# A change to a kernel

A Trainium2 kernel in raw Bass. Each change is traced through the code before it is run; then its result is given, and at the end why.

## The inputs

From the reference program:

~~~python
kernel_name = 'mk_decoder_preln_d2_seqx_r8_04e0b0'
~~~

The reference program's inputs, by name, type and shape:

~~~text
x: float32 [1, 1024, 128]
ctx_768: float32 [1, 6404, 96]
mask_BxS2_bf1: bool [1, 6404]
L0_attn_qkv_w: float32 [384, 128]
L0_attn_q_norm_w: float32 [128]
L0_attn_k_norm_w: float32 [128]
L0_attn_lr_proj_w: float32 [12, 128]
L0_attn_lr_proj_b: float32 [12]
L0_attn_w0: float32 [4, 64, 32]
L0_attn_w1: float32 [4, 32, 64]
L0_attn_w2: float32 [4, 64, 32]
L0_xattn_Wq: float32 [128, 128]
L0_xattn_bq: float32 [128]
L0_xattn_Wk: float32 [96, 128]
L0_xattn_bk: float32 [128]
L0_xattn_Wv: float32 [96, 128]
L0_xattn_bv: float32 [128]
L0_xattn_Wo: float32 [128, 128]
L0_xattn_bo: float32 [128]
L0_ffn_router_w: float32 [160, 128]
L0_ffn_expert_bias: float32 [160]
L0_ffn_w_gate: float32 [160, 64, 128]
L0_ffn_w_down: float32 [160, 128, 64]
L0_ffn_w_gate_shared: float32 [64, 128]
L0_ffn_w_down_shared: float32 [128, 64]
L1_attn_in_proj_w: float32 [128, 512]
L1_attn_conv_w: float32 [256, 4]
L1_attn_conv_b: float32 [256]
L1_attn_x_proj_w: float32 [256, 40]
L1_attn_dt_proj_w: float32 [8, 256]
L1_attn_dt_proj_b: float32 [256]
L1_attn_A_log: float32 [256, 16]
L1_attn_D: float32 [256]
L1_attn_out_proj_w: float32 [256, 128]
L1_attn_ln_g: float32 [128]
L1_attn_ln_b: float32 [128]
L1_xattn_g_norm: float32 [128]
L1_xattn_Wq: float32 [128, 512]
L1_xattn_Wkv: float32 [96, 1024]
L1_xattn_null_kv: float32 [2, 64]
L1_xattn_q_scale: float32 [64]
L1_xattn_k_scale: float32 [64]
L1_xattn_Wo: float32 [512, 128]
L1_xattn_g_out: float32 [128]
L1_ffn_router_gate: float32 [8, 128]
L1_ffn_w_gate: float32 [8, 512, 128]
L1_ffn_router_up: float32 [8, 128]
L1_ffn_w_up: float32 [8, 512, 128]
L1_ffn_router_down: float32 [8, 512]
L1_ffn_w_down: float32 [8, 128, 512]
~~~

## The kernel

This version passes the check below. Parts that the changes do not touch are left out, as marked.

~~~python
import numpy as np
import concourse.bass as bass
from concourse import mybir
from contextlib import ExitStack
P = 128
TOKENS = 1024
TILES = TOKENS // P
D = 128
F32 = mybir.dt.float32
BF16 = mybir.dt.bfloat16
FP16 = mybir.dt.float16
U8 = mybir.dt.uint8
# ... lines 13 to 15 left out
AX = mybir.AxisListType
class Steps:
    def __init__(self, engine, semaphore):
        self.engine, self.semaphore, self.count, self.turn = engine, semaphore, 0, 0
# ... lines 20 to 22 left out
        self.turn, self.count = 0, self.count - counted + turns * per_turn
# ... lines 24 to 30 left out
        ins = nc.vector.bn_stats(stats[:, t, :], x[:, t, :])
    step(ins)
    for t in range(TILES):
        ins = nc.vector.bn_aggr(moments[:, t, :], stats[:, t, :])
# ... lines 35 to 38 left out
        ins = nc.vector.tensor_scalar(out[:, t, :], x[:, t, :], moments[:, t, 0:1], rstd[:, t:t + 1],
                                      ALU.subtract, ALU.mult)
    return ins
H0 = 8
Q_PARTS = (0, 0, 0, 1, 1, 2)
K_PARTS = (0, 1, 2, 0, 1, 0)
ROWS0 = 16 * len(Q_PARTS)
KV = 6404
KVT = 52
KVP = KVT * P
CTX = 96
NULL_TILE, NULL_ROW = KV // P, KV % P
def context_stage(nc, k, d):
    with ExitStack() as ctx:
        sb = lambda name, shape, dt=F32: ctx.enter_context(nc.sbuf_tensor("p_" + name, shape, dt))
        ps = lambda name, shape: ctx.enter_context(nc.psum_tensor("p_" + name, shape, F32))
        sem = lambda name: k.semaphore("p_" + name)
# ... lines 56 to 63 left out
        zeros = sb("zeros", [P, 256])
# ... lines 65 to 75 left out
        psT = ps("T", [P, 4, 256])
        psK0, psV0 = ps("K0", [P, 512]), ps("V0", [P, 2, 256])
        ident = k.ident
        load, consts, dve = sem("load"), sem("consts"), sem("dve")
# ... lines 80 to 92 left out
        def turns(engine, body):
            with engine.Fori(0, TURNS - 1) as u:
                body(u, False)
            body(TURNS - 1, True)
        with nc.Block() as block:
# ... lines 98 to 225 left out
            def _(e):
# ... lines 227 to 283 left out
                turns(e, body)
NH, DH, DHID, CHUNK = 4, 32, 64, 256
CHUNKS = TOKENS // CHUNK
BASE_LR_INV = float(np.log(np.expm1(0.001)))
# ... lines 288 to 293 stand in the diff
        ps = lambda name, shape: ctx.enter_context(nc.psum_tensor("a_" + name, shape, F32))
        sem = lambda name: k.semaphore("a_" + name)
        keys0_loaded = sem("keys0_loaded")
        x, ident = k.x, k.ident
# ... lines 298 to 341 left out
        X = sb("X", [P, 3, DHID])
# ... lines 343 to 345 left out
        M = sb("M", [P, 3, P])
# ... lines 347 to 356 left out
        consts = sem("consts")
        dve, act = sem("dve"), sem("act")
        to_pow, from_pow = sem("to_pow"), sem("from_pow")
# ... lines 360 to 370 left out
        s_X, s_XT0 = sem("X"), sem("XT0")
# ... lines 372 to 375 left out
        with nc.Block() as block:
            @block.sync
            def _(sp):
                sp.dma_start(qkv_w[:], d.qkv_w).then_inc(load, 16)
                sp.dma_start(norm_w[:], d.qk_norm_w.partition_broadcast(P)).then_inc(load, 16)
                sp.dma_start(lr_b[:], d.lr_b.partition_broadcast(P)).then_inc(load, 16)
                sp.dma_start(fast[:], d.fast).then_inc(load, 16)
# ... lines 383 to 392 stand in the diff
                nc.gpsimd.memset(half[:], 0.5).then_inc(consts, 1)
                pool.wait_ge(consts, 2)
                powers = [(rstd[:], var[:], mhalf[:, 0:8]), (rms[:], ms[:], mhalf[:])]
                powers += [(gr[:], gn[:], half[:])] * (CHUNKS - 1)
# ... lines 397 to 406 stand in the diff
                for j in range(2):
                    e.wait_ge(s_tr, j + 1)
                    nc.scalar.activation(xnT[:, 512 * j:512 * j + 512], B[j][:], ACT.Copy).then_inc(s_xT, 1)
                for t in range(TILES):
                    e.wait_ge(s_proj, t + 1)
                    nc.scalar.activation(qkv[:, t, :], B[t][:, 0:396], ACT.Copy).then_inc(s_evac, 1)
# ... lines 413 to 418 left out
                nc.scalar.activation(le[:], la[:], ACT.Exp).then_inc(s_exp, 1)
# ... lines 420 to 425 left out
                for j in range(6):
                    e.wait_ge(s_tr3, j + 1)
                    dst = (qT, kT, vT)[j // 2]
                    nc.scalar.activation(dst[:, 512 * (j % 2):512 * (j % 2) + 512], B[j][:],
                                         ACT.Copy).then_inc(s_T3, 1)
# ... lines 431 to 685 left out
HALF = TOKENS // 2
TILES_IN_TURN = 4
def banks_in_turn(n):
    bank = [i % 3 if i < n - 1 or i % 3 else 1 for i in range(n)]
    return [(bank[i], next(b for b in range(1, n) if bank[(i - b) % n] == bank[i])) for i in range(n)]
MAX_BANKS = banks_in_turn(16)
KEY_TURNS = KVT // TILES_IN_TURN
def xattn0_stage(nc, k, d):
    with ExitStack() as ctx:
        sb = lambda name, shape, dt=F32: ctx.enter_context(nc.sbuf_tensor("x_" + name, shape, dt))
        ps = lambda name, shape: ctx.enter_context(nc.psum_tensor("x_" + name, shape, F32))
# ... lines 697 to 703 stand in the diff
        sum_rows = sb("sum_rows", [P, P])
# ... lines 705 to 707 left out
        qf, qr = sb("qf", [P, TOKENS]), sb("qr", [P, TOKENS])
# ... lines 709 to 743 stand in the diff
                for dst, src in ((wq[:], d.x0_wq), (bq[:], d.x0_bq), (wo[:], d.x0_wo),
                                 (bo[:], d.x0_bo.partition_broadcast(P)), (sum_rows[:], d.sum_rows)):
                    sp.dma_start(dst, src).then_inc(load, 16)
# ... lines 747 to 779 stand in the diff
                e.wait_ge(s_q, 2)
                nc.scalar.activation(qf[:], psE[:, 2:4, :].rearrange("p a b -> p (a b)"), ACT.Identity, bias=bq4[:],
# ... lines 782 to 810 stand in the diff
                e.wait_ge(s_xn, 1)
                for j in range(2):
                    for t in range(4):
                        ins = T.transpose(psE[:, j, P * t:P * t + P], xn[:, 4 * j + t, :], ident[:])
                    ins.then_inc(s_tr, 1)
                e.wait_ge(load, 16 * LOADS)
                for j in range(2):
# ... lines 818 to 905 stand in the diff
                e.wait_ge(from_pow, 1)
# ... lines 907 to 910 left out
                step(V.tensor_tensor(qr[:], qf[:], q_parts[:, 0, :], ALU.subtract))
# ... lines 912 to 943 stand in the diff
GROUPS = EXPERTS // 32
PAIRS_IN_TURN = 4
TURNS_IN_GROUP = 16 // PAIRS_IN_TURN
def moe0_stage(nc, k, d):
    with ExitStack() as ctx:
        sb = lambda name, shape, dt=F32: ctx.enter_context(nc.sbuf_tensor("f_" + name, shape, dt))
        sem = lambda name: k.semaphore("f_" + name)
        B = [ctx.enter_context(nc.psum_tensor(f"f_b{i}", [P, 512], F32)) for i in range(8)]
        x, ident = k.x, k.ident
# ... lines 953 to 959 left out
        logits, probs = sb("logits", [P, TILES, EXPERTS]), sb("probs", [P, TILES, EXPERTS])
# ... lines 961 to 965 left out
        zero = sb("zero", [1, 512])
        weights = sb("weights", [P, PAIRS_IN_TURN, 256])
# ... lines 968 to 972 left out
        load, dve, consts = sem("load"), sem("dve"), sem("consts")
        to_pow, from_pow, s_xn, s_tr, s_xT = sem("to_pow"), sem("from_pow"), sem("xn"), sem("tr"), sem("xT")
        s_logits, s_biased, s_probs = sem("logits"), sem("biased"), sem("probs")
# ... lines 976 to 984 left out
        def turns(engine, body):
            with engine.Fori(0, PAIRS // PAIRS_IN_TURN) as c:
                body(c, c * (2 * PAIRS_IN_TURN))
# ... lines 988 to 996 left out
                def body(c, n):
                    for s in range(PAIRS_IN_TURN):
                        sp.wait_ge(down_mm, n + (2 * s + 2 + DOWN0))
                        sp.dma_start(weights[:, s, :],
                                     d.f0_w[bass.ds(c * PAIRS_IN_TURN + (s + PAIRS_IN_TURN), 1)]
                                     .rearrange("a p n -> p (a n)")).then_inc(w_loaded[s], 16)
# ... lines 1003 to 1031 left out
                def body(c, n):
                    for i in range(2 * PAIRS_IN_TURN):
                        e.wait_ge(gate_mm, n + (i + 1))
                        e.wait_ge(hidden_done, n + (i - 1 + HID0))
                        nc.scalar.activation(act_out[:, i % 2, :], gate_ps[i % 2][:], ACT.Silu).then_inc(silu_done, 1)
# ... lines 1037 to 1085 left out
                def body(c, n):
                    for i in range(2 * PAIRS_IN_TURN):
                        nxt = i + 1
                        open_item(nxt // 2 % PAIRS_IN_TURN, nxt % 2, c * PAIRS_IN_TURN + nxt // 2, n + nxt,
                                  c * 16 + (16 if nxt < 2 * PAIRS_IN_TURN else 32))
                        close_item(i // 2, i % 2, n + i)
# ... lines 1092 to 1139 left out
                def body(c, n):
                    for i in range(2 * PAIRS_IN_TURN):
                        e.wait_ge(silu_done, n + (i + 1 + SILU0))
                        e.wait_ge(comb_mm, n + (i + 1))
                        e.wait_ge(down_mm, n + (i - 1 + DOWN0))
                        V.tensor_tensor(hidden[:, i % 2, :], act_out[:, i % 2, :], comb_ps[i % 2][:], ALU.mult)\
                            .then_inc(hidden_done, 1)
# ... lines 1147 to 1155 left out
def mamba_stage(nc, k, d):
    with ExitStack() as ctx:
        sb = lambda name, shape, dt=F32: ctx.enter_context(nc.sbuf_tensor("ssm_" + name, shape, dt))
        sem = lambda name: k.semaphore("ssm_" + name)
        B = [ctx.enter_context(nc.psum_tensor(f"m_b{i}", [P, TOKENS], F32)) for i in range(4)]
        x, ident = k.x, k.ident
# ... lines 1162 to 1183 left out
        zero = sb("zero", [1, 512])
# ... lines 1185 to 1190 left out
        with nc.Block() as block:
# ... lines 1192 to 1211 left out
                    nc.gpsimd.tensor_tensor(rstd[:], var[:], mhalf[:], ALU.pow).then_inc(S["from_pow"], 1)
# ... lines 1213 to 1314 left out
            def _(e):
# ... lines 1316 to 1365 left out
                with e.Fori(0, STATES) as n:
# ... lines 1367 to 1375 left out
                    for j in range(CH):
                        e.wait_ge(S["scanned"], 2 * n + (j + 1 + SCAN0))
                        e.wait_ge(S["y_mm"], 2 * n + (j - 1 + Y0))
# ... lines 1379 to 1386 left out
                xs = x[:].rearrange("p t f -> p (t f)")
                V.tensor_tensor(xs, xs, B[0][:], ALU.add).then_inc(S["added"], 1)
# ... lines 1389 to 1393 left out
M_PARTS = 2
MAX_BANKS1 = banks_in_turn(8)
def stable_norm(nc, step, x, out, top, stats, moments, var, rstd, to_pow, wait_pow):
    V = nc.vector
    step(V.tensor_reduce(top[:, 0, :], x[:], AX.X, ALU.max))
    step(V.reciprocal(top[:, 1, :], top[:, 0, :]))
    step(V.tensor_tensor(out[:], x[:], top[:, 1, :].unsqueeze(2).to_broadcast([P, TILES, D]), ALU.mult))
# ... lines 1401 to 1406 stand in the diff
        sb = lambda name, shape, dt=F32: ctx.enter_context(nc.sbuf_tensor("y_" + name, shape, dt))
        ps = lambda name, shape: ctx.enter_context(nc.psum_tensor("y_" + name, shape, F32))
        sem = lambda name: k.semaphore("y_" + name)
        x, ident = k.x, k.ident
        ROWS2 = DH1 + M_PARTS
        ks1 = sb("ks1", [P, 2, 2 * KVP], FP16)
# ... lines 1413 to 1416 left out
        probs = sb("probs", [P, TILES_IN_TURN, 2 * 512])
# ... lines 1418 to 1420 left out
        wq, wo = sb("wq", [P, INNER1]), sb("wo", [P, 4, D])
# ... lines 1422 to 1430 left out
        values = sb("values", [P, TILES_IN_TURN, P])
        zero, ones = sb("zero", [P, 512], BF16), sb("ones", [P, DH1])
        maxima = sb("maxima", [P, 2, 4, KEY_TURNS])
        running = sb("running", [P, 2, 2, 256], BF16)
        copied = xl[:].rearrange("p t f -> p (t f)").bitcast(BF16).rearrange("p (s n) -> p s n", s=2)
        copied_halves = sb("copied_halves", [P, 2, 2, 256], BF16)
        mneg, mres = sb("mneg", [P, 8]), sb("mres", [P, 8])
        mpart, mpf = sb("mpart", [P, M_PARTS, 8], FP16), sb("mpf", [P, M_PARTS, 8])
        mrow = sb("mrow", [8 * M_PARTS, P], FP16)
        o_sb, recip = xnT[:, 0:512], xnT[:, 512:1024]
        ysum = sb("ysum", [P, TILES, D])
        psE = ps("E", [P, 4, 512])
        psO = [ps(f"O{i}", [P, 512]) for i in range(2)]
        psM = ps("M", [P, 2, 512])
# ... lines 1445 to 1450 left out
        v_loaded = [sem(f"v_loaded{s}") for s in range(2)]
        LOADS = 7
        UNITS = 8
        LEAD = 2
        PRE = KEY_TURNS + LEAD
        KEYS_AT = (80, 80 * 7, 80 + 80 * 7, 160 * 7)
        PV0, MAX0, SUM0, RUN0 = 4, 1, 2, 2
        def turns(engine, body, first, last):
            for c in range(first):
                body(c)
            with engine.Fori(first, KEY_TURNS - last) as c:
                body(c)
            for c in range(KEY_TURNS - last, KEY_TURNS):
                body(c)
# ... lines 1465 to 1532 left out
                    G.tensor_tensor(rstd[:], var[:], mhalf[:], ALU.pow).then_inc(S["from_pow"], 1)
# ... lines 1534 to 1567 left out
                def put_maxima_in_rows(u):
                    e.wait_ge(S["m_tr"], u + 1)
                    if u:
                        e.wait_ge(S["m_placed"], 16 * M_PARTS * u)
                    A(mrow[:], psO[u % 2][0:8 * M_PARTS, 0:P], ACT.Copy).then_inc(S["m_row"], 1)
# ... lines 1573 to 1577 left out
                e.sem_inc(S["pre_copied"], 2)
# ... lines 1579 to 1595 left out
                    def copy_output(u):
                        e.wait_ge(S["o_mm"], u + 1)
                        if u:
                            e.wait_ge(S["y_mm"], u)
                        A(o_sb, psO[u % 2][:], ACT.Copy).then_inc(S["o_copied"], 1)
# ... lines 1601 to 1627 left out
                def maximum(u, c, qt, out, done):
                    q0 = P * qt
                    for j in range(2):
                        r = slice(DH1 * j, DH1 * j + DH1)
                        ins = T.matmul(out[:, j, :], qa[r, u, j, q0:q0 + P],
                                       ks1[r, u // 2 % 2, c * 512 + KVP * j:c * 512 + KVP * j + 512], start=True, stop=True)
                    ins.then_inc(done, 1)
# ... lines 1635 to 1645 left out
                def scores(u, tile, slot, n):
                    if n >= 2:
                        e.wait_ge(S["exped"], n - 1)
                    for j in range(2):
                        keys = slice(tile * P + KVP * j, tile * P + KVP * j + P)
                        T.matmul(psE[:, 2 * slot + j, :], ks1[:, u // 2 % 2, keys], qa[:, u, j, :], start=True, stop=False)
                        ins = T.matmul(psE[:, 2 * slot + j, :], ks2[:, u // 2 % 2, keys], qb[:, u, j, :],
                                       start=False, stop=True)
                    ins.then_inc(S["scored"], 1)
# ... lines 1655 to 1663 left out
                def place_maxima(u):
                    e.wait_ge(S["m_ready"], u + 1)
                    if u >= 2:
                        e.wait_ge(S["y_done"], u - 1)
                    T.transpose(psO[u % 2][0:8 * M_PARTS, 0:P], mpf[:].rearrange("p a b -> p (a b)"), ident[:])\
                        .then_inc(S["m_tr"], 1)
                def zeros(u, start):
                    for j in range(2):
                        ins = T.matmul(psO[u % 2][DH1 * j:DH1 * j + DH1, :], zero[:, 0:DH1], zero[:], start=start,
                                       stop=not start, skip_group_check=True)
                    return ins
# ... lines 1675 to 1684 left out
                def project(u):
                    e.wait_ge(S["on_done"], u + 1)
                    for t in range(4):
                        ins = T.matmul(psO[u % 2][:, P * t:P * t + P], o_sb[:, P * t:P * t + P], wo[:, u // 2, :],
                                       start=True, stop=True)
                    ins.then_inc(S["y_mm"], 1)
# ... lines 1691 to 1769 left out
                def take(u, c, qt, number, scores=psM[:]):
                    e.wait_ge(S["max_mm"], number + 1)
                    if u:
                        e.wait_ge(S["m_ready"], u)
                    V.tensor_reduce(maxima[:, :, qt, bass.ds(c, 1)], scores, AX.X, ALU.max).then_inc(S["max_done"], 1)
# ... lines 1775 to 1796 left out
                    V.tensor_copy(mpf[:], mpart[:]).then_inc(S["m_ready"], 1)
                def invert(u, part):
                    e.wait_ge(S["s_mm"], u + 1)
                    cols = slice(P * part, P * part + P)
                    V.reciprocal(recip[:, cols], psO[u % 2][:, cols]).then_inc(S["inverted"], 1)
                def normalise(u):
                    e.wait_ge(S["inverted"], 4 * (u + 1))
                    V.tensor_tensor(o_sb, o_sb, recip, ALU.mult).then_inc(S["on_done"], 1)
                def add_output(u):
                    e.wait_ge(S["y_mm"], u + 1)
                    ys = ysum[:, 4 * (u % 2):4 * (u % 2) + 4, :].rearrange("p t f -> p (t f)")
                    if u < 2:
                        V.tensor_copy(ys, psO[u % 2][:]).then_inc(S["y_done"], 1)
                    else:
                        e.wait_ge(S["y_done"], u - 1)
                        V.tensor_tensor(ys, ys, psO[u % 2][:], ALU.add).then_inc(S["y_done"], 1)
# ... lines 1813 to 1862 left out
def moe1_stage(nc, k, d):
    with ExitStack() as ctx:
        sb = lambda name, shape, dt=F32: ctx.enter_context(nc.sbuf_tensor("g_" + name, shape, dt))
        sem = lambda name: k.semaphore("g_" + name)
        B = [ctx.enter_context(nc.psum_tensor(f"g_b{i}", [P, 512], F32)) for i in range(8)]
        x, ident = k.x, k.ident
# ... lines 1869 to 1913 left out
        with nc.Block() as block:
# ... lines 1915 to 1923 left out
                nc.gpsimd.tensor_tensor(rstd[:], var[:], mhalf[:], ALU.pow).then_inc(S["from_pow"], 1)
# ... lines 1925 to 2012 left out
            def _(e):
# ... lines 2014 to 2016 left out
                e.sem_inc(S["y_done"], Y0)
# ... lines 2018 to 2038 left out
                def body(t, first, last):
# ... lines 2040 to 2056 left out
                    if not first:
                        e.wait_ge(S["down_mm"], t)
                        xt = x[:].rearrange("p t f -> p (t f)")[:, bass.ds((t - 1) * D, D)]
                        for ex in range(E1):
# ... lines 2061 to 2066 left out
                            else:
                                ins.then_inc(S["y_done"], 1)
                                e.wait_ge(S["y_done"], t + Y0)
# ... lines 2070 to 2079 left out
class Kernel:
    def __init__(self, nc, stack):
        self.nc = nc
        self.x = stack.enter_context(nc.sbuf_tensor("x", [P, TILES, D], F32))
        self.ident = stack.enter_context(nc.sbuf_tensor("ident_sb", [P, P], F32))
        self.mhalf = stack.enter_context(nc.sbuf_tensor("mhalf", [P, TILES], F32))
        self.keys0 = None
        self.stage, self.held = None, []
    def semaphore(self, name):
        held = self.stage.enter_context(self.nc.semaphore(name))
        self.held.append(held)
        return held
    def run(self, stage, d):
        with ExitStack() as self.stage:
            stage(self.nc, self, d)
            with self.nc.Block() as block:
                @block.gpsimd
                def _(e):
                    for held in self.held:
                        e.sem_clear(held)
        self.held = []
def decoder(nc, d):
# ... lines 2102 to 2108 stand in the diff
            k.run(stage, d)
        stored = stack.enter_context(nc.semaphore("stored"))
        with nc.Block() as block:
            @block.sync
            def _(sp):
                sp.dma_start(d.out[0].rearrange("(t p) f -> p t f", p=P), k.x[:]).then_inc(stored, 16)
                sp.wait_ge(stored, 16)
def layout(w):
# ... lines 2117 to 2142 left out
    mask = np.zeros((2, KVP), bool)
    mask[:, :KV] = w["mask_BxS2_bf1"][0]
    mask[1, KV] = True
# ... lines 2146 to 2151 stand in the diff
    a["x0_wo"] = wo.reshape(2, P, P).transpose(1, 0, 2)
    a["sum_rows"] = np.zeros((P, P), f32)
    for j in range(4):
        a["sum_rows"][32 * j + 16, 32 * j:32 * j + 32] = 1
# ... lines 2156 to 2167 left out
    for to, name in (("m_out_proj", "out_proj_w"), ("m_conv_w", "conv_w"), ("m_conv_b", "conv_b"),
                     ("m_x_proj", "x_proj_w"), ("m_dt_b", "dt_proj_b"), ("m_a_log", "A_log"), ("m_d", "D")):
# ... lines 2170 to 2201 left out
~~~

## The check

Each version is built for the chip and then run in the instruction-level simulator with its race detector on. The run must end, and the outputs must be finite and agree with the reference within bounds. A version can fail by a data race, a semaphore race, a deadlock, NaN or inf, wrong values, a read of memory that it has not written, or a refusal by the build. The simulator fills memory that was never written with NaN and refuses most reads of bytes that still belong to an earlier tile.

## Change 1, to the kernel above

~~~diff
--- before.py
+++ after.py
@@ -288,6 +288,8 @@
 NS_COEFFS = ((4.0848, -6.8946, 2.927), (3.9505, -6.3029, 2.6377), (3.7418, -5.5913, 2.3037),
              (2.8769, -3.1427, 1.2046), (2.8366, -3.0525, 1.2012))
 ROUNDS = len(NS_COEFFS)
+K_ROWS = ((0, 0), (16, 0), (32, 1), (48, 2), (64, 0), (80, 0), (96, 1))
+M_ROW0 = 112
 def ttt_stage(nc, k, d):
     with ExitStack() as ctx:
         sb = lambda name, shape, dt=F32: ctx.enter_context(nc.sbuf_tensor("a_" + name, shape, dt))
@@ -383,10 +385,12 @@
                 sp.dma_start(fast_bd[:], d.fast_bd).then_inc(load, 16)
                 sp.dma_start(w1t_bd[:], d.w1t_bd).then_inc(load, 16)
                 sp.dma_start(block_mask[:], d.block_mask).then_inc(load, 16)
-                for b, part in enumerate(K_PARTS):
-                    sp.dma_start(k.keys0[16 * b:16 * b + 16, :, :],
+                for r, part in K_ROWS:
+                    sp.dma_start(k.keys0[r:r + 16, :, :],
                                  d.k0_dram[:, part, :].rearrange("(h f) n -> f h n", f=16)).then_inc(keys0_loaded, 16)
-                sp.wait_ge(keys0_loaded, 16 * len(K_PARTS))
+                for h in range(H0):
+                    sp.dma_start(k.keys0[M_ROW0:P, h, :], d.key_ones).then_inc(keys0_loaded, 16)
+                sp.wait_ge(keys0_loaded, 16 * (len(K_ROWS) + H0))
             @block.gpsimd
             def _(pool):
                 nc.gpsimd.memset(mhalf[:], -0.5).then_inc(consts, 1)
@@ -397,10 +401,6 @@
                 for n, (out, base, exponent) in enumerate(powers):
                     pool.wait_ge(to_pow, n + 1)
                     nc.gpsimd.tensor_tensor(out, base, exponent, ALU.pow).then_inc(from_pow, 1)
-                    if n == 2:
-                        pool.wait_ge(from_pow, 3)
-                        nc.gpsimd.memset(k.keys0[ROWS0:ROWS0 + 3, :, :], 1.0).then_inc(consts, 1)
-                        pool.wait_ge(consts, 3)
             @block.scalar
             def _(e):
                 step = Steps(e, act)
@@ -697,7 +697,8 @@
         sem = lambda name: k.semaphore("x_" + name)
         x, ident = k.x, k.ident
         ks = k.keys0
-        qs = sb("qs", [ROWS0 + 3, 4, 4, HALF], BF16)
+        qs = sb("qs", [P, 4, 4, HALF], BF16)
+        qm = sb("qm", [P, 4, 2, HALF], BF16)
         wq, bq, bq4 = sb("wq", [P, P]), sb("bq", [P, 1]), sb("bq4", [P, 1])
         wo = sb("wo", [P, 2, P])
         bo = sb("bo", [P, P])
@@ -709,35 +710,61 @@
         q_parts = sb("q_parts", [P, 3, TOKENS], BF16)
         probs = sb("probs", [P, 2, 4, 512])
         values = sb("values", [P, TILES_IN_TURN, P])
-        zero = sb("zero", [P, 512])
-        maxima = sb("maxima", [P, 16, KEY_TURNS])
+        running = probs[:].rearrange("p a b n -> p (a b n)").bitcast(BF16)[:, 0:6 * 2 * CHUNK0]\
+            .rearrange("p (i j n) -> p i j n", i=6, j=2)
+        copied = sb("copied", [P, 2, 2, CHUNK0], BF16)
+        maxima = sb("maxima", [P, 4, 4, CHUNKS0 + 1])
         mneg, mres = sb("mneg", [P, 16]), sb("mres", [P, 16])
         mpart = sb("mpart", [P, 3, 16], BF16)
         mpf = sb("mpf", [P, 3, 16])
         mrow = sb("mrow", [48, P], BF16)
-        o_sb, recip, on = sb("o_sb", [P, 512]), sb("recip", [P, 512]), sb("on", [P, 512])
+        o_sb, on = sb("o_sb", [P, 512]), sb("on", [P, 512])
+        sums, recip = sb("sums", [P, 512]), sb("recip", [P, 512])
         psE = ps("E", [P, 4, 512])
         psO = ps("O", [P, 512])
         psM = [ps(f"M{i}", [P, 512]) for i in range(3)]
-        psX = psM[2]
         q_first = sem("q_first")
         load, consts, dve = sem("load"), sem("consts"), sem("dve")
         to_pow, from_pow = sem("to_pow"), sem("from_pow")
         s_xn, s_tr, s_xT, s_q, s_qf = sem("xn"), sem("tr"), sem("xT"), sem("q"), sem("qf")
         q_split, q_dram, q_stack = sem("q_split"), sem("q_dram"), sem("q_stack")
         v_loaded = [sem(f"v_loaded{s}") for s in range(2)]
+        pre_mm, pre_copied, pre_merged = sem("pre_mm"), sem("pre_copied"), sem("pre_merged")
         scored, exped, pv = sem("scored"), sem("exped"), sem("pv")
         max_mm, max_done = sem("max_mm"), sem("max_done")
         m_ready, m_tr, m_row, m_placed = sem("m_ready"), sem("m_tr"), sem("m_row"), sem("m_placed")
-        o_mm, o_copied, s_mm, on_done, y_mm, y_done = [sem(n) for n in ("o_mm", "o_copied", "s_mm", "on_done",
-                                                                       "y_mm", "y_done")]
+        o_copied, s_mm, s_copied, inverted, on_done, y_mm, y_done = [
+            sem(n) for n in ("o_copied", "s_mm", "s_copied", "inverted", "on_done", "y_mm", "y_done")]
         LOADS = 5
         UNITS = 4
-        EXP0, PV0, MAX0 = 2, 4, 5
-        def turns(engine, body):
-            with engine.Fori(0, KEY_TURNS - 1) as c:
-                body(c, False)
-            body(KEY_TURNS - 1, True)
+        PAIRS = 8 * CHUNKS0
+        EARLY = PAIRS // 4
+        LEAD = 12
+        PLACE_AT, SUMS_AT, OUTPUT_AT = 46, 2, 20
+        INVERT_AT = (4, 8, 10, 12)
+        def kinds_in_tile(u, t):
+            if u == UNITS - 1:
+                return {SUMS_AT: ["sums"], OUTPUT_AT: ["output"]}.get(t, [])
+            kinds = ["max"] * (3 if t in ((12, 24, 36) if u == 0 else (6, 14, 28, 36, 41)) else 2)
+            if t == PLACE_AT:
+                kinds[-1] = "place"
+            if u and t == SUMS_AT:
+                kinds[-1] = "sums"
+            if u and t == OUTPUT_AT:
+                kinds[-1] = "output"
+            return kinds
+        in_tile = {}
+        entry, pair = EARLY + LEAD + 1, PAIRS + LEAD
+        for u in range(UNITS):
+            for t in range(TILES0):
+                for kind in kinds_in_tile(u, t):
+                    if kind == "max" and pair == UNITS * PAIRS:
+                        continue
+                    in_tile.setdefault((u, t), []).append((kind, entry, pair // PAIRS, pair % PAIRS))
+                    entry, pair = entry + 1, pair + (kind == "max")
+        LAST_ENTRY = entry
+        def pair_place(pair):
+            return pair // 8, pair // 4 % 2, pair % 4
         with nc.Block() as block:
             @block.sync
             def _(sp):
@@ -747,33 +774,50 @@
                 sp.wait_ge(q_split, 1)
                 sp.dma_start(d.q0_dram, q_parts[:]).then_inc(q_dram, 16)
                 sp.wait_ge(q_dram, 16)
+                sp.wait_ge(consts, 2)
                 for u in range(UNITS):
                     hg, qh = u // 2, u % 2
-                    for b, part in enumerate(Q_PARTS):
-                        sp.dma_start(qs[16 * b:16 * b + 16, u, :, :],
-                                     d.q0_dram[64 * hg:64 * hg + 64, part, HALF * qh:HALF * qh + HALF]
-                                     .rearrange("(h f) n -> f h n", f=16)).then_inc(q_stack if u else q_first, 16)
+                    src = lambda part: d.q0_dram[64 * hg:64 * hg + 64, part, HALF * qh:HALF * qh + HALF]\
+                        .rearrange("(h f) n -> f h n", f=16)
+                    odd = lambda part: d.q0_dram[64 * hg:64 * hg + 64, part, HALF * qh:HALF * qh + HALF]\
+                        .rearrange("(h two f) n -> two f h n", f=16, two=2)[1]
+                    for b, part in enumerate(QM_PARTS):
+                        r = 64 + 16 * b
+                        sp.dma_start(qm[r:r + 16, u, :, :], odd(part)).then_inc(q_stack if u else q_first, 16)
+                    for r, part in QS_ROWS:
+                        sp.dma_start(qs[r:r + 16, u, :, :], src(part)).then_inc(q_stack if u else q_first, 16)
                 for u in range(UNITS):
                     hg = u // 2
                     sp.wait_ge(m_row, u + 1)
                     for part in range(3):
-                        r = ROWS0 + part
+                        r = M_ROW0 + part
                         sp.dma_start(qs[r:r + 1, u, :, :],
                                      mrow[16 * part:16 * part + 16, :]).then_inc(m_placed, 16)
-                    def body(c, last):
-                        for i in range(0, TILES_IN_TURN, 2):
-                            sp.wait_ge(pv, c * TILES_IN_TURN + (KVT * u + i - 2 + PV0))
-                            sp.dma_start(values[:, i:i + 2, :], d.v0_dram[:, bass.ds(c * TILES_IN_TURN + i, 2),
-                                                                          P * hg:P * hg + P]).then_inc(v_loaded[i // 2], 16)
-                    turns(sp, body)
+                    for t in range(0, TILES0, 2):
+                        g, n = LOADS_IN_UNIT * u + t // 2, min(2, TILES0 - t)
+                        before = g - 2
+                        if before >= 0:
+                            sp.wait_ge(pv, TILES0 * (before // LOADS_IN_UNIT)
+                                       + min(2 * (before % LOADS_IN_UNIT) + 2, TILES0))
+                        i = 2 * (g % 2)
+                        sp.dma_start(values[:, i:i + n, :], d.v0_dram[:, t:t + n, P * hg:P * hg + P])\
+                            .then_inc(v_loaded[g % 2], 16)
             @block.gpsimd
             def _(e):
-                nc.gpsimd.memset(zero[:], 0.0).then_inc(consts, 1)
                 e.wait_ge(to_pow, 1)
                 nc.gpsimd.tensor_tensor(rstd[:], var[:], mhalf[:], ALU.pow).then_inc(from_pow, 1)
+                e.wait_ge(from_pow, 1)
+                for n, (cleared, value) in enumerate(((qm[64:P, :, :, :], 0.0), (qs[64:P, :, :, :], 0.0),
+                                                      (running, LOWEST), (maxima[:], LOWEST))):
+                    nc.gpsimd.memset(cleared, value).then_inc(consts, 1)
+                    e.wait_ge(consts, n + 1)
+                for u in range(UNITS):
+                    e.wait_ge(inverted, 4 * (u + 1))
+                    if u:
+                        e.wait_ge(y_mm, u)
+                    nc.gpsimd.tensor_tensor(on[:], o_sb[:], recip[:], ALU.mult).then_inc(on_done, 1)
             @block.scalar
             def _(e):
-                e.sem_inc(exped, EXP0)
                 for j in range(2):
                     e.wait_ge(s_tr, j + 1)
                     nc.scalar.activation(xnT[:, 512 * j:512 * j + 512], psE[:, j, :], ACT.Copy).then_inc(s_xT, 1)
@@ -782,29 +826,50 @@
                                      scale=0.25)
                 nc.scalar.activation(q_parts[:, 0, :], psE[:, 2:4, :].rearrange("p a b -> p (a b)"), ACT.Identity,
                                      bias=bq4[:], scale=0.25).then_inc(s_qf, 1)
-                def put_maxima_in_rows(u):
+                def put_maxima_in_rows(u, entry):
                     e.wait_ge(m_tr, u + 1)
                     if u:
                         e.wait_ge(m_placed, 48 * u)
-                    nc.scalar.activation(mrow[:], psM[0][0:48, 0:P], ACT.Copy).then_inc(m_row, 1)
-                put_maxima_in_rows(0)
-                for u in range(UNITS):
-                    def body(c, last):
-                        for i in range(TILES_IN_TURN):
-                            n = c * TILES_IN_TURN + (KVT * u + i)
-                            for g in range(2):
-                                e.wait_ge(scored, 2 * n + (g + 1))
-                                if g == 0:
-                                    e.wait_ge(pv, n + (PV0 - 1))
-                                nc.scalar.activation(probs[:, i % 2, 2 * g:2 * g + 2, :], psE[:, 2 * g:2 * g + 2, :],
-                                                     ACT.Exp).then_inc(exped, 1)
-                    turns(e, body)
-                    e.wait_ge(o_mm, u + 1)
+                    nc.scalar.activation(mrow[:], psM[2 * entry % 3][0:48, 0:P], ACT.Copy).then_inc(m_row, 1)
+                def copy_output(u):
+                    e.wait_ge(pv, TILES0 * (u + 1))
                     if u:
                         e.wait_ge(on_done, u)
                     nc.scalar.activation(o_sb[:], psO[:], ACT.Copy).then_inc(o_copied, 1)
-                    if u + 1 < UNITS:
-                        put_maxima_in_rows(u + 1)
+                def copy_sums(u, entry):
+                    e.wait_ge(s_mm, u + 1)
+                    if u:
+                        e.wait_ge(inverted, 4 * u)
+                    nc.scalar.activation(sums[:], psM[2 * entry % 3][:], ACT.Copy).then_inc(s_copied, 1)
+                for n in range(3 * EARLY):
+                    e.wait_ge(pre_mm, 2 * n + 2)
+                    if n >= 2:
+                        e.wait_ge(pre_merged, n - 1)
+                    nc.scalar.activation(copied[:, n % 2, :, :], psE[:, 2 * (n % 2):2 * (n % 2) + 2, 0:CHUNK0],
+                                         ACT.Copy).then_inc(pre_copied, 1)
+                put_maxima_in_rows(0, EARLY + 1)
+                def weights(u, t, g):
+                    n = TILES0 * u + t
+                    e.wait_ge(scored, 2 * n + (g + 1))
+                    if g == 0 and n >= 2:
+                        e.wait_ge(pv, n - 1)
+                    if n < 2:
+                        e.wait_ge(m_ready, 1)
+                    nc.scalar.activation(probs[:, n % 2, 2 * g:2 * g + 2, :], psE[:, 2 * g:2 * g + 2, :],
+                                         ACT.Exp).then_inc(exped, 1)
+                for u in range(UNITS):
+                    for t in range(TILES0):
+                        weights(u, t, 0)
+                        if u and t == 0:
+                            copy_output(u - 1)
+                        weights(u, t, 1)
+                        for kind, entry, _, _ in in_tile.get((u, t - 1), ()):
+                            if kind == "place":
+                                put_maxima_in_rows(u + 1, entry)
+                            if kind == "sums":
+                                copy_sums(u - 1, entry)
+                copy_output(UNITS - 1)
+                copy_sums(UNITS - 1, LAST_ENTRY)
             @block.tensor
             def _(e):
                 T = nc.tensor
@@ -818,88 +883,103 @@
                     e.wait_ge(s_xT, j + 1)
                     T.matmul(psE[:, 2 + j, :], wq[:], xnT[:, 512 * j:512 * j + 512], start=True, stop=True)\
                         .then_inc(s_q, 1)
-                e.wait_ge(q_first, 16 * len(Q_PARTS))
+                e.wait_ge(q_first, 16 * (len(QM_PARTS) + len(QS_ROWS)))
                 e.wait_ge(s_qf, 1)
-                def maximum(u, c, i):
-                    j, q0 = i // 4, P * (i % 4)
-                    bank, back = MAX_BANKS[i]
-                    e.wait_ge(max_done, c * 16 + (16 * KEY_TURNS * u + i - back + 1 + MAX0))
-                    T.matmul(psM[bank][:], qs[0:ROWS0, u, j, q0:q0 + P],
-                             ks[0:ROWS0, 4 * (u // 2) + j, bass.ds(c * 512, 512)], start=True, stop=True).then_inc(max_mm, 1)
-                def scores(u, tile, n, g):
-                    e.wait_ge(exped, 2 * n + (g - 1 + EXP0))
+                def maximum(u, pair, banks, done):
+                    c, h, qt = pair_place(pair)
+                    for j in range(2):
+                        r = slice(64 * j, 64 * j + 64)
+                        q = qm[r, u, h, P * qt:P * qt + P] if j else qs[r, u, 2 * h, P * qt:P * qt + P]
+                        T.matmul(banks[j], q, ks[r, 4 * (u // 2) + 2 * h + j, CHUNK0 * c:CHUNK0 * c + CHUNK0],
+                                 start=True, stop=True).then_inc(done, 1)
+                def free_banks(entry):
+                    e.wait_ge(max_done, max(2 * entry - 1, 0))
+                    return psM[2 * entry % 3], psM[(2 * entry + 1) % 3]
+                def next_maximum(u, pair, entry):
+                    maximum(u, pair, [bank[:, 0:CHUNK0] for bank in free_banks(entry)], max_mm)
+                def scores(u, t, g):
+                    n = TILES0 * u + t
+                    if n:
+                        e.wait_ge(exped, 2 * n + g - 1)
                     for j in (2 * g, 2 * g + 1):
-                        ins = T.matmul(psE[:, j, :], ks[:, 4 * (u // 2) + j, bass.ds(tile * P, P)],
-                                       qs[:, u, j, :], start=True, stop=True)
+                        ins = T.matmul(psE[:, j, :], ks[:, 4 * (u // 2) + j, P * t:P * t + P], qs[:, u, j, :],
+                                       start=True, stop=True)
                     ins.then_inc(scored, 1)
-                def weigh(u, c, n, i):
-                    e.wait_ge(exped, 2 * n + (2 + EXP0))
-                    if i % 2 == 0:
-                        e.wait_ge(v_loaded[i // 2], 16 * c + 16 * (KEY_TURNS * u + 1))
+                def weigh(u, t):
+                    n, g = TILES0 * u + t, LOADS_IN_UNIT * u + t // 2
+                    e.wait_ge(exped, 2 * n + 2)
+                    if t % 2 == 0:
+                        e.wait_ge(v_loaded[g % 2], 16 * (g // 2 + 1))
+                    if u and t == 0:
+                        e.wait_ge(o_copied, u)
+                    i = 2 * (g % 2) + t % 2
                     for j in range(4):
                         ins = T.matmul(psO[32 * j:32 * j + 32, :], values[:, i, 32 * j:32 * j + 32],
-                                       probs[:, i % 2, j, :], start=False, stop=False, skip_group_check=True)
+                                       probs[:, n % 2, j, :], start=(t == 0), stop=(t == TILES0 - 1),
+                                       skip_group_check=True)
                     ins.then_inc(pv, 1)
-                def place_maxima(u):
+                def place_maxima(u, entry):
                     e.wait_ge(m_ready, u + 1)
-                    T.transpose(psM[0][0:48, 0:P], mpf[:].rearrange("p a b -> p (a b)"), ident[:]).then_inc(m_tr, 1)
-                with e.Fori(0, KEY_TURNS) as c:
-                    for i in range(16):
-                        maximum(0, c, i)
-                place_maxima(0)
-                e.wait_ge(q_stack, 16 * (UNITS - 1) * len(Q_PARTS))
-                e.wait_ge(consts, 1)
-                def start(u):
-                    e.wait_ge(m_placed, 48 * (u + 1))
-                    if u:
-                        e.wait_ge(o_copied, u)
-                    for j in range(4):
-                        T.matmul(psO[32 * j:32 * j + 32, :], zero[:, 0:32], zero[:], start=True, stop=False,
-                                 skip_group_check=True)
-                    for g in range(2):
-                        scores(u, 0, KVT * u, g)
-                start(0)
-                for u in range(UNITS):
-                    nxt = u + 1
-                    def body(c, last):
-                        for i in range(TILES_IN_TURN):
-                            n = c * TILES_IN_TURN + (KVT * u + i)
-                            more = not (last and i == TILES_IN_TURN - 1)
-                            if more:
-                                scores(u, c * TILES_IN_TURN + (i + 1), n + 1, 0)
-                            if nxt < UNITS:
-                                maximum(nxt, c, 4 * i)
-                            if more:
-                                scores(u, c * TILES_IN_TURN + (i + 1), n + 1, 1)
-                            if nxt < UNITS:
-                                maximum(nxt, c, 4 * i + 1)
-                                maximum(nxt, c, 4 * i + 2)
-                            weigh(u, c, n, i)
-                            if nxt < UNITS:
-                                maximum(nxt, c, 4 * i + 3)
-                    turns(e, body)
-                    for j in range(4):
-                        ins = T.matmul(psO[32 * j:32 * j + 32, :], zero[:, 0:32], zero[:], start=False, stop=True,
-                                       skip_group_check=True)
-                    ins.then_inc(o_mm, 1)
+                    T.transpose(free_banks(entry)[0][0:48, 0:P], mpf[:].rearrange("p a b -> p (a b)"), ident[:])\
+                        .then_inc(m_tr, 1)
+                def sum_up(u, entry):
                     e.wait_ge(o_copied, u + 1)
-                    e.wait_ge(max_done, 16 * KEY_TURNS * min(nxt + 1, UNITS) + MAX0)
-                    T.matmul(psX[:], sum_rows[:], o_sb[:], start=True, stop=True).then_inc(s_mm, 1)
-                    if nxt < UNITS:
-                        place_maxima(nxt)
-                        start(nxt)
+                    T.matmul(free_banks(entry)[0][:], sum_rows[:], o_sb[:], start=True, stop=True).then_inc(s_mm, 1)
+                def project(u, entry):
                     e.wait_ge(on_done, u + 1)
+                    bank = free_banks(entry)[0]
                     for t in range(4):
-                        ins = T.matmul(psX[:, P * t:P * t + P], on[:, P * t:P * t + P], wo[:, u // 2, :],
+                        ins = T.matmul(bank[:, P * t:P * t + P], on[:, P * t:P * t + P], wo[:, u // 2, :],
                                        start=True, stop=True)
                     ins.then_inc(y_mm, 1)
-                    e.wait_ge(y_done, u + 1)
+                def use_banks(u, kind, entry, pair_unit, pair):
+                    if kind == "max":
+                        next_maximum(pair_unit, pair, entry)
+                    elif kind == "place":
+                        place_maxima(u + 1, entry)
+                    elif kind == "sums":
+                        sum_up(u - 1, entry)
+                    else:
+                        project(u - 1, entry)
+                for p in range(PAIRS):
+                    if p % 4 == 3:
+                        next_maximum(0, p, p // 4)
+                    else:
+                        n = 3 * (p // 4) + p % 4
+                        if n >= 2:
+                            e.wait_ge(pre_copied, n - 1)
+                        maximum(0, p, [psE[:, 2 * (n % 2) + j, 0:CHUNK0] for j in range(2)], pre_mm)
+                e.wait_ge(q_stack, 16 * (UNITS - 1) * (len(QM_PARTS) + len(QS_ROWS)))
+                next_maximum(1, 0, EARLY)
+                place_maxima(0, EARLY + 1)
+                for p in range(1, LEAD):
+                    next_maximum(1, p, EARLY + 1 + p)
+                e.wait_ge(pre_copied, 3 * EARLY)
+                e.wait_ge(m_placed, 48)
+                for g in range(2):
+                    scores(0, 0, g)
+                for u in range(UNITS):
+                    for t in range(TILES0):
+                        nu, nt = (u, t + 1) if t + 1 < TILES0 else (u + 1, 0)
+                        uses = list(in_tile.get((u, t), ()))
+                        if nu < UNITS:
+                            if nt == 0:
+                                e.wait_ge(m_placed, 48 * (nu + 1))
+                            scores(nu, nt, 0)
+                            if len(uses) == 3:
+                                use_banks(u, *uses.pop(0))
+                            scores(nu, nt, 1)
+                        if len(uses) == 2:
+                            use_banks(u, *uses.pop(0))
+                        weigh(u, t)
+                        if uses:
+                            use_banks(u, *uses.pop(0))
+                sum_up(UNITS - 1, LAST_ENTRY)
+                project(UNITS - 1, LAST_ENTRY + 1)
             @block.vector
             def _(e):
                 V = nc.vector
                 step = Steps(e, dve)
-                e.sem_inc(pv, PV0)
-                e.sem_inc(max_done, MAX0)
                 norm_statistics(nc, step, x, stats, moments, 1e-5, var[:]).then_inc(to_pow, 1)
                 e.wait_ge(load, 16 * LOADS)
                 V.tensor_scalar(bq4[:], bq[:], 0.25, None, ALU.mult)
@@ -912,32 +992,94 @@
                 step(V.tensor_copy(q_parts[:, 1, :], qr[:]))
                 step(V.tensor_tensor(qf[:], qr[:], q_parts[:, 1, :], ALU.subtract))
                 V.tensor_copy(q_parts[:, 2, :], qf[:]).then_inc(q_split, 1)
-                def finish(u):
-                    qh = u % 2
-                    e.wait_ge(s_mm, u + 1)
-                    step(V.reciprocal(recip[:], psX[:]))
-                    V.tensor_tensor(on[:], o_sb[:], recip[:], ALU.mult).then_inc(on_done, 1)
-                    e.wait_ge(y_mm, u + 1)
-                    xs = x[:, 4 * qh:4 * qh + 4, :].rearrange("p t f -> p (t f)")
-                    V.tensor_tensor(xs, xs, psX[:], ALU.add).then_inc(y_done, 1)
-                for u in range(UNITS):
-                    with e.Fori(0, KEY_TURNS) as c:
-                        for i in range(16):
-                            n = c * 16 + (16 * KEY_TURNS * u + i)
-                            e.wait_ge(max_mm, n + 1)
-                            V.tensor_reduce(maxima[:, i, bass.ds(c, 1)], psM[MAX_BANKS[i][0]][:], AX.X, ALU.max)\
-                                .then_inc(max_done, 1)
-                    e.wait_ge(max_done, 16 * KEY_TURNS * (u + 1) + MAX0)
-                    step(V.tensor_reduce(mneg[:], maxima[:], AX.X, ALU.max, negate=True))
+                taken = [0]
+                def take(u, pair, entry):
+                    c, h, qt = pair_place(pair)
+                    for j in range(2):
+                        taken[0] += 1
+                        e.wait_ge(max_mm, taken[0])
+                        V.tensor_reduce(maxima[:, 2 * h + j, qt, c:c + 1], psM[(2 * entry + j) % 3][:, 0:CHUNK0], AX.X,
+                                        ALU.max).then_inc(max_done, 1)
+                    if pair == PAIRS - 1:
+                        e.wait_ge(max_done, 2 * entry + 2)
+                        give_maxima(u)
+                def merge(n, pair):
+                    c, h, qt = pair_place(pair)
+                    e.wait_ge(pre_copied, n + 1)
+                    if n >= 6:
+                        e.wait_ge(pre_merged, n - 5)
+                    mine = running[:, 3 * h + qt, :, :]
+                    V.tensor_tensor(mine, mine, copied[:, n % 2, :, :], ALU.max).then_inc(pre_merged, 1)
+                def end_running():
+                    e.wait_ge(pre_merged, 3 * EARLY)
+                    width = CHUNK0
+                    while width > 62:
+                        width //= 2
+                        step(V.tensor_tensor(running[:, :, :, 0:width], running[:, :, :, 0:width],
+                                             running[:, :, :, width:2 * width], ALU.max))
+                    for h in range(2):
+                        ins = V.tensor_reduce(maxima[:, 2 * h:2 * h + 2, 0:3, CHUNKS0].rearrange("p j q -> p q j"),
+                                              running[:, 3 * h:3 * h + 3, :, 0:width], AX.X, ALU.max)
+                    step(ins)
+                def give_maxima(u):
+                    if u == 0:
+                        end_running()
+                    columns = maxima[:, :, :, 0:CHUNKS0 + (u == 0)]
+                    step(V.tensor_reduce(mneg[:], columns.rearrange("p j q n -> p (j q) n"), AX.X, ALU.max, negate=True))
                     step(V.tensor_copy(mpart[:, 0, :], mneg[:]))
                     step(V.tensor_tensor(mres[:], mneg[:], mpart[:, 0, :], ALU.subtract))
                     step(V.tensor_copy(mpart[:, 1, :], mres[:]))
                     step(V.tensor_tensor(mneg[:], mres[:], mpart[:, 1, :], ALU.subtract))
                     step(V.tensor_copy(mpart[:, 2, :], mneg[:]))
+                    if u:
+                        e.wait_ge(m_tr, u)
                     V.tensor_copy(mpf[:], mpart[:]).then_inc(m_ready, 1)
+                    e.wait_ge(m_ready, u + 1)
+                def pass_on(semaphore, count, entry):
+                    e.wait_ge(semaphore, count)
+                    if entry:
+                        e.wait_ge(max_done, 2 * entry)
+                    e.sem_inc(max_done, 2)
+                def add_output(u, entry):
+                    e.wait_ge(y_mm, u + 1)
+                    xs = x[:, 4 * (u % 2):4 * (u % 2) + 4, :].rearrange("p t f -> p (t f)")
+                    if u >= 2:
+                        e.wait_ge(y_done, u - 1)
+                    V.tensor_tensor(xs, xs, psM[2 * entry % 3][:], ALU.add).then_inc(y_done, 1)
+                def invert(u, part):
+                    e.wait_ge(s_copied, u + 1)
                     if u:
-                        finish(u - 1)
-                finish(UNITS - 1)
+                        e.wait_ge(on_done, u)
+                    cols = slice(P * part, P * part + P)
+                    V.reciprocal(recip[:, cols], sums[:, cols]).then_inc(inverted, 1)
+                e.wait_ge(consts, 4)
+                for p in range(PAIRS):
+                    if p % 4 == 3:
+                        take(0, p, p // 4)
+                    else:
+                        merge(3 * (p // 4) + p % 4, p)
+                take(1, 0, EARLY)
+                pass_on(m_row, 1, EARLY + 1)
+                for p in range(1, LEAD):
+                    take(1, p, EARLY + 1 + p)
+                for u in range(UNITS):
+                    for t in range(TILES0):
+                        for kind, entry, pair_unit, pair in in_tile.get((u, t), ()):
+                            if kind == "max":
+                                take(pair_unit, pair, entry)
+                            elif kind == "place":
+                                pass_on(m_row, u + 2, entry)
+                            elif kind == "sums":
+                                pass_on(s_copied, u, entry)
+                            else:
+                                add_output(u - 1, entry)
+                                pass_on(y_done, u, entry)
+                        if u and t in INVERT_AT:
+                            invert(u - 1, INVERT_AT.index(t))
+                pass_on(s_copied, UNITS, LAST_ENTRY)
+                for part in range(4):
+                    invert(UNITS - 1, part)
+                add_output(UNITS - 1, LAST_ENTRY + 1)
                 e.wait_ge(y_done, UNITS)
 EXPERTS, INTER0, TOP0, SCALE0 = 160, 64, 8, 2.5
 PAIRS = EXPERTS // 2
@@ -1401,6 +1543,11 @@
     norm_statistics(nc, step, out, stats, moments, 1e-5, var[:]).then_inc(to_pow, 1)
     wait_pow()
     step(norm_apply(nc, out, moments, rstd, out))
+CHUNK0, CHUNKS0 = 496, 13
+TILES0 = 51
+LOADS_IN_UNIT = 26
+QS_ROWS = ((0, 0), (16, 1), (32, 0), (48, 0), (64, 2), (96, 1))
+QM_PARTS = (0, 1, 0)
 LOWEST = -3e38
 def xattn1_stage(nc, k, d):
     with ExitStack() as ctx:
@@ -2102,7 +2249,7 @@
     with ExitStack() as stack:
         k = Kernel(nc, stack)
         k.run(context_stage, d)
-        with nc.sbuf_tensor("keys0", [ROWS0 + 3, H0, KVP], BF16) as k.keys0:
+        with nc.sbuf_tensor("keys0", [P, H0, KVP], BF16) as k.keys0:
             k.run(ttt_stage, d)
             k.run(xattn0_stage, d)
         for stage in (moe0_stage, mamba_stage, xattn1_stage, moe1_stage):
@@ -2146,6 +2293,8 @@
     a["mask_keys"], a["mask_sums"] = mask[0].reshape(KVT, P).T, mask[1].reshape(KVT, P).T
     a["null_k"] = np.tile(w["L1_xattn_null_kv"][0], (8, 1))
     a["null_v"] = np.tile(w["L1_xattn_null_kv"][1], (8, 1))[None]
+    a["key_ones"] = np.zeros((P - M_ROW0, KVP), bf16)
+    a["key_ones"][:3] = 1
     a["x0_wq"], a["x0_bq"], a["x0_bo"] = w["L0_xattn_Wq"], w["L0_xattn_bq"].reshape(P, 1), w["L0_xattn_bo"]
     wo = np.zeros((2, 4, 32, P), f32)
     wo[:, :, :16] = w["L0_xattn_Wo"].reshape(2, 4, 16, P)
~~~

### Trace

1. Hunks in order.
   - `K_ROWS`, `M_ROW0` are new.
   - ttt SP loads `keys0` rows by `K_ROWS`, plus eight `key_ones` loads. The Pool memset of ones goes.
   - xattn0 buffers: `qs` to P rows, new `qm`, `running` (alias of `probs`), `copied`, `sums`; `maxima` is [P,4,4,14]; `zero` and `psX` go.
   - New schedule table `in_tile`.
   - SP, Pool, ACT, PE and DVE bodies are rewritten over `psE`, `psO`, `psM[3]`.
   - Constants, `keys0` at P rows, `key_ones` in `layout`.

2. Keys. `K_ROWS` has 7 loads and H0 gives 8, so the wait is 16*15, equal to the increments. Rows 0..111 come from 7 groups of 16 and rows 112..127 from `key_ones` [16, KVP], so all 128 rows are written. The removed memset was `consts` 3, and its wait goes with it; waits on `consts` in left-out lines cannot be seen.

3. Do the split products survive? K parts by row: 0:0, 16:0, 32:1, 48:2, 64:0, 80:0, 96:1. `QS_ROWS`: 0:0, 16:1, 32:0, 48:0, 64:2, 96:1, row 80 left zero. Products: k0q0, k0q1, k1q0, k2q0, k0q2, k1q1. These are the old six pairs. Rows 112..114 carry the negated maximum against ones; rows 115..127 are zero on both sides. For odd heads, `qm` at 64, 80, 96 holds parts 0, 1, 0 against k0, k0, k1: an approximate score. It only shifts the exponent, so numerator and sum scale alike.

4. Are `qm`/`qs` zeros ordered before the DMAs? Pool memsets raise `consts` to 1 and 2, and SP does `sp.wait_ge(consts, 2)` before its first load. `q_first` gets 9 loads and PE waits 16*(3+6). `q_stack` gets 27, waited as 16*3*9. `odd` splits 64 rows as h=2, two=2, f=16, matching `qm[r, u, h]` for head 2h+1. K=64 operands both start at 0 or at 64, and the two row tiles write different banks.

5. Coverage: 496*13=6448 and 51*128=6528, both beyond the 6404 keys (`KV`). The maximum sees padding columns only among 6404..6447.

6. Early phase: PAIRS=104, EARLY=26. Pair p with p%4==3 goes to entry p//4; the other 78 go through `psE`. For n=2, PE waits `pre_copied` 1, the count freeing slot 0; ACT waits `pre_copied`'s counterpart `pre_merged` 1 to reuse `copied[0]`. For n=77 both wait 76. Merge n shares `running` with n-6 and waits `pre_merged` n-5. The first merge follows `consts` 4, so `running` holds LOWEST, not NaN.

7. `end_running`: width 496, 248, 124, 62, each in a `step`. Reduces cover qt 0..2, column 13. qt 3 keeps LOWEST in column 13 and real values in 0..12; qt 0..2 the reverse. `give_maxima(0)` reads 14 columns, all memset or written. Later units read 13, all rewritten by that unit's takes.

8. Does `running` clash with `probs`? It spans 5952*2=11904 bytes of 16384, reaching both slots. ACT's first two tiles wait `m_ready` 1, which DVE raises after the stepped reads. Closed.

9. Bank ring. Entry e uses slots 2e and 2e+1 modulo 3; their previous users are 2e-3 and 2e-2, so `max_done` must reach 2e-1, which `free_banks` asks. Takes add 1+1, `pass_on` adds 2 after waiting the consumer and `max_done` 2e, so its sequencer increment cannot overtake earlier reduces. Entries: 0..25, 26 for (1,0), 27 place, 28..38 for pairs 1..11, then 39: it matches `EARLY + LEAD + 1`. DVE reads `psM[(2*entry+j)%3]` and ACT `psM[2*entry%3]`, the same banks PE wrote.

10. Schedule counts. u=0: 102+3-1=104 maxima, so pair goes 116 to 220. Unit 1 needs 92 more; 95 are issued by tile 45, so `m_ready` 2 precedes place at 46. u=1: 102+5-3=104, with 95 before tile 46. u=2: 92 real, the last 12 skipped, place retained. The empty and single-use lists still reach `use_banks` after `weigh`; no three-use list occurs where `nu` is absent.

11. Could the unit edge deadlock? At u=0, t=50 PE waits `m_placed` 96 before `scores(1,0)`. SP reaches that row DMA after load g=25, whose wait is pv 48; PE has weighed through tile 49. `m_row` 2 comes from ACT after tile 47, whose scores were issued at t=46, before place. SP then places rows. Load 26 waits pv 50, load 27 waits pv 51. `weigh(1,0)` waits `v_loaded[0]` 16*14: g=0,2..24 is 13 loads plus g=26. Slot for g=25 is index 2, freed for g=27 at pv 51.

12. `psE` ring: scores n,g waits exped 2n+g-1, the previous tile's same half. `probs` slot n%2 waits pv n-1, the weigh of n-2. At n=0 PE has waited `pre_copied` 78. `psO` at t=0 uses start=True on four disjoint quadrants, after `o_copied` u; ACT's copy waits pv 51u, which the preceding weighs meet, and comes after `weights(u,0,0)`.

13. Output chain, u=1: ACT copies `psO` at tile 0; PE sums after weigh 2; ACT copies `sums` after tile 3 weights; DVE inverts at 4, 8, 10, 12; Pool multiplies at inverted 4; PE projects at 20; DVE adds. Overwrites: `sums` waits inverted 4u, `recip` waits on_done u, `on` waits y_mm u, `o_sb` waits on_done u. Pool's operands `o_sb`, `recip`, `on` are SBUF, legal since GpSimd cannot reach PSUM per the Trainium skill's PSUM page; `sums` exists for that path.

14. Tail: LAST_ENTRY's `sum_up` waits o_copied 4, ACT supplies it after pv 204 and on_done 3. `copy_sums(3)` waits inverted 12. `pass_on(s_copied,4)`, four inverts, Pool at 16, project at LAST_ENTRY+1 with max_done 2L+1, reached by the pass of 2. `y_done` 4 ends it.

15. Maxima rows: `mpf` waits m_tr u, `mrow` waits m_placed 48u. The DMA to `qs` row 112 overlaps in time only with reads of rows 0..63 of that unit, disjoint bytes.

16. Space: added bytes are 8192+3968+2048+64 less 2048, about 12 KiB; visible tensors with `keys0` (106496) come near 190 KB, below 208 KiB. PSUM is 4+1+3 banks. -3e38 is finite in bf16. `bf16` in `layout` sits among unseen lines.

17. Weighing: every wait count traced matches its producers, and no cycle was found. The riskiest access is ACT writing `probs` over `running`, closed by `e.wait_ge(m_ready, 1)`. Residual risk lies in unseen lines, such as a `consts` wait in ttt, and builder limits on patterns. The forecast is a pass.

Verdict before the run: it passes the check (chance of passing: 83 in 100).

### Result

The version passed the check. It also gave the right result on a Trainium2 chip.

## Why change 1 passed

A near version failed with a semaphore race:

~~~text
SemaphoreRace: PE (I-3418) waits for semaphore $181 x_q_first >= 96, which can be met by SP (I-1823) (incremented it to 16), SP (I-1824) (incremented it to 32), SP (I-1825) (incremented it to 48), SP (I-1826) (incremented it to 64), SP (I-1827) (incremented it to 80), SP (I-1828) (incremented it to 96) and also by SP (I-1826) (incremented it to 64), SP (I-1827) (incremented it to 80), SP (I-1828) (incremented it to 96), SP (I-1829) (incremented it to 112), SP (I-1830) (incremented it to 128), SP (I-1831) (incremented it to 144): on hardware the wait may pass after either.
~~~

From that version to this one:

~~~diff
--- before.py
+++ after.py
@@ -884,5 +884,5 @@
                     T.matmul(psE[:, 2 + j, :], wq[:], xnT[:, 512 * j:512 * j + 512], start=True, stop=True)\
                         .then_inc(s_q, 1)
-                e.wait_ge(q_first, 16 * len(Q_PARTS))
+                e.wait_ge(q_first, 16 * (len(QM_PARTS) + len(QS_ROWS)))
                 e.wait_ge(s_qf, 1)
                 def maximum(u, pair, banks, done):
~~~

The printed place where this rewrite most easily breaks is the count on `q_first`. For unit 0, SP now issues three loads into `qm` (`QM_PARTS`) and six into `qs` (`QS_ROWS`). Each does `.then_inc(q_stack if u else q_first, 16)`, so nine loads raise the semaphore to 144. SP does not wait between them. `e.wait_ge(q_first, 16 * (len(QM_PARTS) + len(QS_ROWS)))` asks for 144, which only all nine complete loads can give.

The near version kept `16 * len(Q_PARTS)`, which is 96. Its message names the wait `x_q_first >= 96` and two sets of SP increments that can meet it: I-1823 to I-1828, or I-1826 to I-1831. PE could then start `maximum` while some rows of `qm` or `qs` are still in flight.

The message shows the checker's rule at work: among equal DMA increments none of which the waiter has waited for, as here, one that a wait did not count must be ordered after the wait or after the increments that the wait counted. The DMA page supports it, because DMAs from one queue are not ordered in completion and only the full count means all data landed.

Elsewhere the handoffs hold. `e.wait_ge(m_ready, 1)` keeps `probs` off `running`. The wait for `2 * entry - 1` on `max_done` frees each `psM` bank, and `pass_on` waits for the consumer before it adds 2.

The trace in hindsight. The forecast was right. Step 4 decided it: nine loads, 16*(3+6) = 144, matches the wait that the near version got wrong, though step 17 ranked the `probs` alias as riskier.

Step 10 is false in "The empty and single-use lists still reach `use_banks`": an empty list skips `if uses:` and issues nothing.
Step 15 is false in "overlaps in time only with reads of rows 0..63 of that unit": the unit's maxima are all taken before its `m_ready`, so by the row DMA none of those reads remains.
Step 13 is false in "`sums` exists for that path": Pool reads `recip`, which DVE writes to SBUF whether its source is in PSUM or not. The copy into `sums` lets `pass_on(s_copied, u, entry)` release the `psM` bank before the four `invert` calls.

Steps 2, 16 and 17 rested partly on left-out lines: a later `consts` wait in `ttt_stage`, the space total, the name `bf16`. The build and the passing run settle these doubts for this version; the chip's right result is separate evidence.

To carry over. When a change adds DMAs that increment one semaphore without waits between them, recount the loads and check that the consumer's wait asks for the full new total, since a smaller one can be met by different subsets.
